# A change to a kernel

A Trainium2 kernel in Tile for eight cores. Each change is traced through the code before it is run; then its result is given, and at the end why.

## The inputs

From the reference program:

~~~python
kernel_name = 'mk_adaln_d1_jaxref_r4_9f0040'
_drawn_inputs = setup_float32
def setup_float32(seed: int=0):
    np.random.seed(seed)
    _w = jnp.asarray
    def _L0_attn_setup():
        import jax, jax.numpy as jnp
        import numpy as np
        D_INNER = 256
        STATE = 16
        DT_RANK = 64
        def _combine(carry, nxt):
            a1, b1 = carry
            a2, b2 = nxt
            return (a1 * a2, a2 * b1 + b2)
        key = jax.random.key(0)
        k_u, k_x, k_dt, k_b = jax.random.split(key, 4)
        u = jax.random.normal(k_u, (2, 512, D_INNER), dtype=jnp.float32)
        A_log = jnp.broadcast_to(jnp.log(jnp.arange(1, STATE + 1, dtype=jnp.float32))[None, :], (D_INNER, STATE))
        W_x = jax.random.normal(k_x, (DT_RANK + 2 * STATE, D_INNER), dtype=jnp.float32) * 0.02
        W_dt = jax.random.normal(k_dt, (D_INNER, DT_RANK), dtype=jnp.float32) * 0.02
        dt_init = jnp.exp(jax.random.uniform(k_b, (D_INNER,), dtype=jnp.float32) * (np.log(0.1) - np.log(0.001)) + np.log(0.001))
        b_dt = dt_init + jnp.log(-jnp.expm1(-dt_init))
        D_param = jnp.ones((D_INNER,), dtype=jnp.float32)
        return {'u': u, 'A_log': A_log, 'W_x': W_x, 'W_dt': W_dt, 'b_dt': b_dt, 'D_param': D_param}
    _L0_attn_in = _L0_attn_setup()
    def _L0_ffn_setup():
        import jax, jax.numpy as jnp
        import numpy as np
        TOP_K = 2
        key = jax.random.key(0)
        k1, k2, k3 = jax.random.split(key, 3)
        B, S, H, E = (4, 512, 256, 8)
        hidden_states = jax.random.normal(k1, (B, S, H), dtype=jnp.float32)
        Wg = jax.random.normal(k2, (H, E), dtype=jnp.float32) * H ** (-0.5)
        We = jax.random.normal(k3, (E, H, H), dtype=jnp.float32) * H ** (-0.5)
        be = jnp.zeros((E, H), dtype=jnp.float32)
        return {'hidden_states': hidden_states, 'Wg': Wg, 'We': We, 'be': be}
    _L0_ffn_in = _L0_ffn_setup()
    _L0_c = _w((lambda *s: np.random.randn(*s).astype(np.float32) * 0.05)(8, 256))
    _L0_wmod = _w((lambda *s: np.random.randn(*s).astype(np.float32) * 0.05)(256, 6 * 256) * 256 ** (-0.5))
    _d = {'L0_attn_u': _L0_attn_in['u'], 'L0_attn_A_log': _L0_attn_in['A_log'], 'L0_attn_W_x': _L0_attn_in['W_x'], 'L0_attn_W_dt': _L0_attn_in['W_dt'], 'L0_attn_b_dt': _L0_attn_in['b_dt'], 'L0_attn_D_param': _L0_attn_in['D_param'], 'L0_ffn_Wg': _L0_ffn_in['Wg'], 'L0_ffn_We': _L0_ffn_in['We'], 'L0_ffn_be': _L0_ffn_in['be'], 'L0_c': _L0_c, 'L0_wmod': _L0_wmod}
    _x0 = _d['L0_attn_u']
    _d['L0_attn_u'] = jax.random.normal(jax.random.fold_in(jax.random.key(0), 1), (8, 1024, 256), dtype=_x0.dtype)
    del _x0
    return _d
def setup_float32(seed=0):
    import zlib
    import numpy as np
    out = dict(_drawn_inputs(seed))
    spreads = {'L0_attn_D_param': (1.0, 0.2), 'L0_ffn_be': (0.0, 0.448)}
    factors = {'L0_attn_A_log': 8.0, 'L0_attn_W_x': 5.976, 'L0_attn_W_dt': 8.0, 'L0_attn_b_dt': 7.774}
    for name, (base, spread) in spreads.items():
        noise = np.random.default_rng([zlib.crc32(name.encode()), seed]).standard_normal(out[name].shape)
        drawn = base * np.exp(spread * noise) if base else spread * noise
        out[name] = jnp.asarray(drawn.astype(out[name].dtype))
    for name, factor in factors.items():
        out[name] = (out[name] * factor).astype(out[name].dtype)
    return out
def setup_inputs():
    return {k: jnp.asarray(v).astype(jnp.bfloat16) for k, v in setup_float32(0).items()}
~~~

## The kernel

This version passes the check below.

~~~python
import concourse.bass as bass
import concourse.tile as tile
from concourse import mybir
F32 = mybir.dt.float32
BF = mybir.dt.bfloat16
A = mybir.ActivationFunctionType
O = mybir.AluOpType
PSUM = bass.MemoryType.PSUM
L, D, N, E = 1024, 256, 16, 8
NB = L // 128
CHUNKS = [(0, 128), (128, 256), (384, 256), (640, 256), (896, 128)]
G0 = 3
MAXCH = 256
LA = 20
PT = mybir.EngineType
def input_shard_spec():
    return {
        "L0_attn_u": (("core_a", "core_b", "hbm"), None, None),
        "L0_c": (("core_a", "core_b", "hbm"), None),
    }
def kernel(tc, ins, outs):
    nc = tc.nc
    out = outs[0]
    V, G, S, T = nc.vector, nc.gpsimd, nc.scalar, nc.tensor
    u_d = ins["L0_attn_u"]
    c_dram = nc.dram_tensor("c_scratch", [16, L], BF)
    dst = [nc.dram_tensor(f"gdst{j}", [8 * 128, CHUNKS[j][1] * 2], BF) for j in range(len(CHUNKS))]
    with (
        tc.tile_pool(name="const", bufs=1) as cp,
        tc.tile_pool(name="apool", bufs=8) as ap_,
        tc.tile_pool(name="bdpool", bufs=4) as bdp,
        tc.tile_pool(name="hpool", bufs=3) as hp,
        tc.tile_pool(name="chpool", bufs=5) as chp,
        tc.tile_pool(name="work", bufs=2) as wp,
        tc.tile_pool(name="small", bufs=3) as sp,
        tc.tile_pool(name="pmm", bufs=1, space=PSUM) as pmm,
        tc.tile_pool(name="pb", bufs=4, space=PSUM) as pbp,
        tc.tile_pool(name="pacc", bufs=2, space=PSUM) as pacc,
        tc.tile_pool(name="pxg", bufs=1, space=PSUM) as pxg,
        tc.manual_schedule(engines={PT.SP}),
    ):
        ccol = cp.tile([128, 2], BF, name="ccol")
        x = cp.tile([128, NB, D], BF, name="x")
        wmod = cp.tile([128, 2, 6 * D], BF, name="wmod")
        wx = cp.tile([96, D], BF, name="wx")
        wdt = cp.tile([128, 2, 64], BF, name="wdt")
        bdt = cp.tile([128, 2], BF, name="bdt")
        alog = cp.tile([128, 2, N], BF, name="alog")
        dpar = cp.tile([128, 2], BF, name="dpar")
        wg = cp.tile([128, 2, E], BF, name="wg")
        we = cp.tile([128, 2, E, D], BF, name="we")
        be = cp.tile([E, D], BF, name="be")
        xv = u_d[0, :, :].rearrange("(c p) d -> p c d", p=128)
        wmv = ins["L0_wmod"][:, :].rearrange("(k p) m -> p k m", p=128)
        wev = ins["L0_ffn_We"][:, :, :].rearrange("e (k p) m -> k p e m", p=128)
        nc.sync.dma_start(ccol[:], ins["L0_c"][0, :].rearrange("(k p) -> p k", p=128))
        S.dma_start(wmod[:, :, 0:768], wmv[:, :, 0:768])
        nc.sync.dma_start(x[:, 0:G0], xv[:, 0:G0])
        S.dma_start(wdt[:], ins["L0_attn_W_dt"][:, :].rearrange("(k p) r -> p k r", p=128))
        nc.sync.dma_start(wx[:], ins["L0_attn_W_x"][:, :])
        nc.sync.dma_start(bdt[:], ins["L0_attn_b_dt"][:].rearrange("(k p) -> p k", p=128))
        nc.sync.dma_start(x[:, G0:NB], xv[:, G0:NB])
        nc.sync.dma_start(alog[:], ins["L0_attn_A_log"][:, :].rearrange("(k p) n -> p k n", p=128))
        nc.sync.dma_start(dpar[:], ins["L0_attn_D_param"][:].rearrange("(k p) -> p k", p=128))
        nc.sync.dma_start(wmod[:, :, 768:1536], wmv[:, :, 768:1536])
        nc.sync.dma_start(we[:, 0], wev[0])
        nc.sync.dma_start(we[:, 1], wev[1])
        nc.sync.dma_start(wg[:], ins["L0_ffn_Wg"][:, :].rearrange("(k p) e -> p k e", p=128))
        nc.sync.dma_start(be[:], ins["L0_ffn_be"][:, :])
        ones = cp.tile([128, 128], BF, name="ones")
        V.memset(ones[:], 1.0)
        ident = cp.tile([128, 128], BF, name="ident")
        G.affine_select(ident[:], ones[:], pattern=[[-1, 128]], compare_op=O.is_equal, fill=0.0,
                        base=0, channel_multiplier=1)
        mhalf = cp.tile([128, NB], F32, name="mhalf")
        V.memset(mhalf[:], -0.5)
        euler = cp.tile([128, 2], F32, name="euler")
        V.memset(euler[:], 2.718281828459045)
        warm = cp.tile([128, 1], F32, name="warm")
        S.activation(warm[:], mhalf[:, 0:1], A.Softplus)
        nct = cp.tile([128, 2], F32, name="nct")
        V.tensor_scalar(nct[:], ccol[:], -80.0, -1.0, op0=O.max, op1=O.mult)
        sig = cp.tile([128, 2], F32, name="sig")
        G.tensor_tensor(sig[:], euler[:], nct[:], op=O.pow)
        mv = cp.tile([128, NB, 2], F32, name="mv")
        vpe = cp.tile([128, NB], F32, name="vpe")
        rs = cp.tile([128, NB], F32, name="rs")
        xh = cp.tile([128, NB, D], BF, name="xh")
        st8 = cp.tile([128, NB, 6], F32, name="st8")
        def ln_stats(c0, c1):
            for c in range(c0, c1):
                V.bn_stats(st8[:, c], x[:, c])
            for c in range(c0, c1):
                V.bn_aggr(mv[:, c], st8[:, c])
            V.tensor_scalar(vpe[:, c0:c1], mv[:, c0:c1, 1], 1e-5, None, op0=O.add)
            G.tensor_tensor(rs[:, c0:c1], vpe[:, c0:c1], mhalf[:, c0:c1], op=O.pow)
        def ln_norm(c0, c1):
            for c in range(c0, c1):
                V.tensor_scalar(xh[:, c], x[:, c], mv[:, c, 0:1], rs[:, c:c + 1], op0=O.subtract, op1=O.mult)
        ln_stats(0, G0)
        V.tensor_scalar(sig[:], sig[:], 1.0, None, op0=O.add)
        V.reciprocal(sig[:], sig[:])
        sil = cp.tile([128, 2], F32, name="sil")
        V.tensor_tensor(sil[:], sig[:], ccol[:], op=O.mult)
        shl = cp.tile([128, 2, 2], BF, name="shl")
        V.tensor_copy(shl[:, :, 0], sil[:])
        V.tensor_tensor(shl[:, :, 1], sil[:], shl[:, :, 0], op=O.subtract)
        wxT = cp.tile([128, 2, 96], BF, name="wxT")
        wdtT = cp.tile([64, 2, 128], BF, name="wdtT")
        mod = cp.tile([128, 5, 2], F32, name="mod")
        def modpart(j0, j1):
            pm = pmm.tile([128, 10, 2], F32, name="pm", tag="pmm")
            for j in range(j0, j1):
                for k in range(2):
                    T.matmul(pm[:, j, :], lhsT=wmod[:, k, j * 128:(j + 1) * 128], rhs=shl[:, k, :],
                             start=(k == 0), stop=(k == 1))
            V.tensor_reduce(mod[:].rearrange("p a b -> p (a b)")[:, j0:j1], pm[:, j0:j1],
                            axis=mybir.AxisListType.X, op=O.add)
        ln_norm(0, G0)
        pt2 = pbp.tile([128, 2, 128], BF, name="ptw2", tag="pb")
        for k in range(2):
            T.transpose(pt2[:64, k, :], wdt[:, k], ident[:])
        modpart(0, 6)
        ca1 = cp.tile([128, 2], F32, name="ca1")
        V.tensor_scalar(ca1[:], mod[:, 1], 1.0, None, op0=O.add)
        sa, sb = mod[:, 0], mod[:, 3]
        uT = cp.tile([128, 2, L], BF, name="uT")
        pxt = []
        for k in range(2):
            pt = pbp.tile([128, G0 * 128], BF, name="pxt", tag="pb")
            for c in range(G0):
                T.transpose(pt[:, c * 128:(c + 1) * 128], xh[:, c, k * 128:(k + 1) * 128], ident[:])
            pxt.append(pt)
        pt = pmm.tile([128, 2, 128], BF, name="ptw", tag="pmm")
        for k in range(2):
            T.transpose(pt[:, k, :96], wx[:, k * 128:(k + 1) * 128], ident[:96, :96])
        for k in range(2):
            S.activation(uT[:, k, 0:G0 * 128], pxt[k][:], A.Identity, scale=ca1[:, k:k + 1], bias=sa[:, k:k + 1])
        V.tensor_copy(wxT[:, :], pt[:, :, :96])
        V.tensor_copy(wdtT[:], pt2[:64])
        bdtf = cp.tile([128, 2], F32, name="bdtf")
        G.tensor_copy(bdtf[:], bdt[:])
        dtrT = cp.tile([96, L], BF, name="dtrT")
        dt = cp.tile([128, 2, L], F32, name="dt")
        dtu = cp.tile([128, 2, L], BF, name="dtu")
        dtuT = cp.tile([128, NB, D], BF, name="dtuT")
        btok = cp.tile([128, NB, N], BF, name="btok")
        An = cp.tile([128, 2, N], F32, name="An")
        def proj(pool, tag, w, c0):
            for o in range(0, w, 512):
                e = min(w, o + 512)
                sl = slice(c0 * 128 + o, c0 * 128 + e)
                pd = pool.tile([96, 512], F32, name="pd", tag=tag)
                for k in range(2):
                    T.matmul(pd[:, :e - o], lhsT=wxT[:, k], rhs=uT[:, k, sl], start=(k == 0), stop=(k == 1))
                S.activation(dtrT[:, sl], pd[:, :e - o], A.Copy)
                nc.sync.dma_start(c_dram[:, sl], dtrT[80:96, sl])
        def btoks(c0, c1, pool, tag):
            pbt = pool.tile([128, 8, N], F32, name="pbt", tag=tag)
            for c in range(c0, c1):
                for k in range(2):
                    T.matmul(pbt[:, c - c0], lhsT=uT[:, k, c * 128:(c + 1) * 128], rhs=wxT[:, k, 64:80],
                             start=(k == 0), stop=(k == 1))
            V.tensor_copy(btok[:, c0:c1], pbt[:, :c1 - c0])
        def deltas(c0, w, k, pool, tag):
            for o in range(0, w, 512):
                e = min(w, o + 512)
                sl = slice(c0 * 128 + o, c0 * 128 + e)
                pt = pool.tile([128, 512], F32, name="pdt", tag=tag)
                T.matmul(pt[:, :e - o], lhsT=wdtT[:, k], rhs=dtrT[0:64, sl], start=True, stop=True)
                S.activation(dt[:, k, sl], pt[:, :e - o], A.Softplus, bias=bdtf[:, k:k + 1])
        def dtus(c0, w, k):
            sl = slice(c0 * 128, c0 * 128 + w)
            V.tensor_tensor(dtu[:, k, sl], dt[:, k, sl], uT[:, k, sl], op=O.mult)
        def dtuTs(c0, c1):
            pt = pmm.tile([128, c1 - c0, 2, 128], BF, name="pdu", tag="pmm")
            for c in range(c0, c1):
                for k in range(2):
                    T.transpose(pt[:, c - c0, k], dtu[:, k, c * 128:(c + 1) * 128], ident[:])
            V.tensor_copy(dtuT[:, c0:c1], pt[:].rearrange("p c k d -> p c (k d)"))
        bdgs = {}
        def mkbdg(c):
            bdg = bdp.tile([128, N, 128], BF, name="bdg", tag="bdg")
            G.affine_select(bdg[:], btok[:, c, :, None].to_broadcast([128, N, 128]),
                            pattern=[[0, N], [-1, 128]], compare_op=O.is_equal, fill=0.0,
                            base=0, channel_multiplier=1)
            bdgs[c] = bdg
        proj(pbp, "pb", G0 * 128, 0)
        btoks(0, G0, pbp, "pb")
        deltas(0, G0 * 128, 0, pbp, "pb")
        deltas(0, G0 * 128, 1, pbp, "pb")
        ga = cp.tile([128, 2], F32, name="ga")
        gq = cp.tile([128, 2], F32, name="gq")
        gd_ = cp.tile([128, 2], F32, name="gd_")
        V.tensor_scalar(gq[:], mod[:, 2], -0.25, None, op0=O.min)
        V.scalar_tensor_tensor(gd_[:], mod[:, 2], 0.25, gq[:], op0=O.max, op1=O.subtract)
        V.scalar_tensor_tensor(gd_[:], mod[:, 2], 0.0, gd_[:], op0=O.is_ge, op1=O.mult)
        V.tensor_tensor(ga[:], gq[:], gd_[:], op=O.add)
        gaD = cp.tile([128, 2], F32, name="gaD")
        V.tensor_tensor(gaD[:], ga[:], dpar[:], op=O.mult)
        S.activation(An[:], alog[:], A.Exp)
        mkbdg(0)
        G.tensor_scalar(An[:], An[:], -1.0, 1.0, op0=O.mult, op1=O.mult)
        ln_stats(G0, 8)
        modpart(6, 10)
        cb1 = cp.tile([128, 2], F32, name="cb1")
        V.tensor_scalar(cb1[:], mod[:, 4], 1.0, None, op0=O.add)
        ln_norm(G0, 8)
        dga = cp.tile([128, 2, 128], BF, name="dga")
        dgD = cp.tile([128, 2, 128], BF, name="dgD")
        srep = cp.tile([128, 2, 2, 128], BF, name="srep")
        for k in range(2):
            G.tensor_scalar(dgD[:, k], ident[:], gaD[:, k:k + 1], 1.0, op0=O.mult, op1=O.mult)
            G.tensor_scalar(dga[:, k], ident[:], ga[:, k:k + 1], 1.0, op0=O.mult, op1=O.mult)
        dtus(0, G0 * 128, 0)
        dtus(0, G0 * 128, 1)
        dtuTs(0, G0)
        gb = cp.tile([128, D], BF, name="gb")
        sbc = cp.tile([128, 2, E, E], BF, name="sbc")
        wes = cp.tile([128, 2, E, D], BF, name="wes")
        wgs = cp.tile([128, 2, E], BF, name="wgs")
        bes = cp.tile([E, D], BF, name="bes")
        lbrow = cp.tile([1, E], BF, name="lbrow")
        def prep_gb():
            pg = pmm.tile([128, D], F32, name="pg", tag="pmm")
            for q in range(4):
                T.matmul(pg[:], lhsT=srep[:, q // 2, q % 2, :], rhs=wmod[:, q // 2, 5 * D:6 * D],
                         start=(q == 0), stop=(q == 3))
            q_ = cp.tile([128, D], F32, name="q_")
            d_ = cp.tile([128, D], F32, name="d_")
            V.tensor_scalar(q_[:], pg[:], -0.25, None, op0=O.min)
            V.scalar_tensor_tensor(d_[:], pg[:], 0.25, q_[:], op0=O.max, op1=O.subtract)
            V.scalar_tensor_tensor(d_[:], pg[:], 0.0, d_[:], op0=O.is_ge, op1=O.mult)
            V.tensor_tensor(gb[:], q_[:], d_[:], op=O.add)
        def prep_srep():
            for k in range(2):
                for i in range(2):
                    G.tensor_scalar(srep[:, k, i, :], ones[:], shl[:, k, i:i + 1], 1.0, op0=O.mult, op1=O.mult)
        def prep_wes(k, i):
            S.activation(wes[:, k, 4 * i:4 * i + 4], we[:, k, 4 * i:4 * i + 4], A.Copy, scale=cb1[:, k:k + 1])
        def prep_wes2(k, i):
            V.tensor_tensor(wes[:, k, 4 * i:4 * i + 4], wes[:, k, 4 * i:4 * i + 4],
                            gb[:, None, :].to_broadcast([128, 4, D]), op=O.mult)
        def prep_bias():
            G.memset(sbc[:], 0.0)
            for e in range(E):
                G.tensor_copy(sbc[:, :, e, e], sb)
            for k in range(2):
                G.tensor_scalar(wgs[:, k], wg[:, k], cb1[:, k:k + 1], 1.0, op0=O.mult, op1=O.mult)
        def prep_bias2():
            pb8 = pmm.tile([E, D], F32, name="pb8", tag="pmm")
            T.matmul(pb8[:], lhsT=ident[0:E, 0:E], rhs=be[:], start=True, stop=False)
            for e in range(E):
                for k in range(2):
                    T.matmul(pb8[:], lhsT=sbc[:, k, e], rhs=we[:, k, e, :], start=False, stop=(e == E - 1 and k == 1))
            V.tensor_tensor(bes[:], pb8[:], gb[0:E, :], op=O.mult)
            plb = pmm.tile([1, E], F32, name="plb", tag="pmm")
            for k in range(2):
                T.matmul(plb[:], lhsT=sbc[:, k, 0, 0:1], rhs=wg[:, k, :], start=(k == 0), stop=(k == 1))
            V.tensor_copy(lbrow[:], plb[:])
        def g1_uT():
            for k in range(2):
                pt = pmm.tile([128, (8 - G0) * 128], BF, name="pxt1", tag="pmm")
                for c in range(G0, 8):
                    T.transpose(pt[:, (c - G0) * 128:(c - G0 + 1) * 128], xh[:, c, k * 128:(k + 1) * 128], ident[:])
                S.activation(uT[:, k, G0 * 128:1024], pt[:], A.Identity, scale=ca1[:, k:k + 1], bias=sa[:, k:k + 1])
        def g1_proj():
            proj(pxg, "pxg", (8 - G0) * 128, G0)
        UT = {128: 0.34, 256: 0.66}
        osb = cp.tile([128, NB, D], BF, name="osb")
        units = []
        for j, (t0, ch) in enumerate(CHUNKS):
            for k in range(2):
                for n in range(N):
                    units.append((j, k, n))
        U = len(units)
        tstart = []
        t = 0.0
        for (j, k, n) in units:
            tstart.append(t)
            t += UT[CHUNKS[j][1]]
        tend = t
        events = {}
        late = []
        def at(time, fn):
            for u in range(U):
                if tstart[u] >= time:
                    events.setdefault(u, []).append((time, fn))
                    return
            late.append((time, fn))
        bfix, atile, pbt_, htile, crept, acct = {}, {}, {}, {}, {}, {}
        hprev = [None, None]
        def emit_exp(u):
            j, k, n = units[u]
            t0, ch = CHUNKS[j]
            if n % 4 == 0:
                a_ = ap_.tile([128, 4 * MAXCH], F32, name="a", tag="a")
                atile[(j, k, n // 4)] = a_
                G.memset(a_[:, 0:4 * ch:ch], 0.0)
            i = n % 4
            S.activation(atile[(j, k, n // 4)][:, i * ch + 1:(i + 1) * ch], dt[:, k, t0 + 1:t0 + ch], A.Exp,
                         scale=An[:, k, n:n + 1])
        def npb_of(j):
            return 512 // CHUNKS[j][1]
        def emit_b(u):
            j, k, n = units[u]
            t0, ch = CHUNKS[j]
            npb = npb_of(j)
            if n % npb:
                return
            if n == 0 and j > 0:
                ea = sp.tile([128, N], F32, name="ea")
                G.tensor_scalar(ea[:], An[:, k], dt[:, k, t0:t0 + 1], 1.0, op0=O.mult, op1=O.mult)
                S.activation(ea[:], ea[:], A.Exp)
                bf = sp.tile([128, N], BF, name="bf")
                G.tensor_tensor(bf[:], ea[:], htile[(j - 1, k)][:, :, CHUNKS[j - 1][1] - 1], op=O.mult)
                bfix[(j, k)] = bf
            pb = pbp.tile([128, npb, ch], F32, name="pb", tag="pb")
            for s in range(ch // 128):
                T.matmul(pb[:, :, s * 128:(s + 1) * 128], lhsT=dtuT[:, t0 // 128 + s, k * 128:(k + 1) * 128],
                         rhs=bdgs[t0 // 128 + s][:, n:n + npb, :], start=True, stop=True, skip_group_check=True)
            if j > 0:
                T.matmul(pb[:, :, 0], lhsT=ident[:], rhs=bfix[(j, k)][:, n:n + npb], start=False, stop=True,
                         skip_group_check=True)
            pbt_[(j, k, n // npb)] = pb
        def emit_crep(j):
            t0, ch = CHUNKS[j]
            crep_ = wp.tile([128, N * MAXCH], BF, name="crep")
            crept[j] = crep_[:, :N * ch].rearrange("p (n l) -> p n l", n=N)
            nc.sync.dma_start(crept[j], c_dram[:, t0:t0 + ch].unsqueeze(0).to_broadcast([128, N, ch]))
        def emit_scan(u):
            j, k, n = units[u]
            t0, ch = CHUNKS[j]
            npb = npb_of(j)
            if n == 0:
                h_ = hp.tile([128, N * MAXCH], BF, name="h", tag="h")
                htile[(j, k)] = h_[:, :N * ch].rearrange("p (n l) -> p n l", n=N)
            if n % npb:
                return
            i = n % 4
            V.tensor_tensor_scan(out=htile[(j, k)][:, n:n + npb].rearrange("p n l -> p (n l)"),
                                 data0=atile[(j, k, n // 4)][:, i * ch:(i + npb) * ch],
                                 data1=pbt_[(j, k, n // npb)][:].rearrange("p n l -> p (n l)"),
                                 initial=0.0, op0=O.mult, op1=O.add)
        chts = {}
        def emit_cmul(j, k, g, eng):
            t0, ch = CHUNKS[j]
            cht_ = chp.tile([128, 4 * MAXCH], BF, name="cht", tag="cht")
            cht = cht_[:, :4 * ch].rearrange("p (n l) -> p n l", n=4)
            eng.tensor_tensor(cht, htile[(j, k)][:, 4 * g:4 * g + 4], crept[j][:, 4 * g:4 * g + 4], op=O.mult)
            chts[(j, k, g)] = cht
        def emit_accinit(j):
            t0, ch = CHUNKS[j]
            c0 = t0 // 128
            acc_ = pacc.tile([128, 2, D], F32, name="acc", tag="acc")
            acct[j] = acc_
            T.matmul(acc_[:, :ch // 128], lhsT=ident[:], rhs=x[:, c0:c0 + ch // 128], start=True, stop=False, skip_group_check=True)
            for s in range(ch // 128):
                acc = acct[j][:, s]
                for k in range(2):
                    T.matmul(acc[:, k * 128:(k + 1) * 128], lhsT=uT[:, k, t0 + s * 128:t0 + (s + 1) * 128],
                             rhs=dgD[:, k], start=False, stop=False, skip_group_check=True)
        def emit_acc(j, k, g):
            t0, ch = CHUNKS[j]
            cht = chts[(j, k, g)]
            for s in range(ch // 128):
                for i in range(4):
                    T.matmul(acct[j][:, s, k * 128:(k + 1) * 128], lhsT=cht[:, i, s * 128:(s + 1) * 128],
                             rhs=dga[:, k], start=False, stop=(g == 3 and i == 3), skip_group_check=True)
        def ffn_events(j, base):
            t0, ch = CHUNKS[j]
            c0, nb = t0 // 128, ch // 128
            R = {}
            def f0():
                st = sp.tile([128, 2, 6], F32, name="st2")
                mv2 = sp.tile([128, 2, 2], F32, name="mv2")
                for s in range(nb):
                    V.bn_stats(st[:, s], acct[j][:, s])
                    V.bn_aggr(mv2[:, s], st[:, s])
                v2 = sp.tile([128, 2], F32, name="v2")
                V.tensor_scalar(v2[:, :nb], mv2[:, :nb, 1], 1e-5, None, op0=O.add)
                r2 = sp.tile([128, 2], F32, name="r2")
                G.tensor_tensor(r2[:, :nb], v2[:, :nb], mhalf[:, :nb], op=O.pow)
                nm = sp.tile([128, 2], F32, name="nm")
                for s in range(nb):
                    G.tensor_scalar(nm[:, s:s + 1], mv2[:, s, 0:1], r2[:, s:s + 1], -1.0, op0=O.mult, op1=O.mult)
                R.update(r2=r2, nm=nm)
            def f1():
                xh2 = wp.tile([128, 2, D], BF, name="xh2")
                for s in range(nb):
                    S.activation(xh2[:, s], acct[j][:, s], A.Identity, scale=R["r2"][:, s:s + 1], bias=R["nm"][:, s:s + 1])
                pt = pmm.tile([128, 2, 2, 128], BF, name="pt2", tag="pmm")
                for s in range(nb):
                    for k in range(2):
                        T.transpose(pt[:, s, k], xh2[:, s, k * 128:(k + 1) * 128], ident[:])
                R.update(xh2=xh2, pt=pt)
            def f2():
                xT = wp.tile([128, 2, 2, 128], BF, name="xT")
                S.activation(xT[:, :nb], R["pt"][:, :nb], A.Copy)
                pl = pmm.tile([128, 2, E], F32, name="pl", tag="pmm")
                for s in range(nb):
                    for k in range(2):
                        T.matmul(pl[:, s], lhsT=xT[:, s, k], rhs=wgs[:, k], start=(k == 0), stop=False)
                    T.matmul(pl[:, s], lhsT=ones[0:1, :], rhs=lbrow[:], start=False, stop=True)
                R.update(pl=pl)
            def f3():
                lg = sp.tile([128, 2, 8], F32, name="lg")
                V.tensor_copy(lg[:, :nb], R["pl"][:, :nb])
                top = sp.tile([128, 2, 8], F32, name="top")
                for s in range(nb):
                    V.max(top[:, s], lg[:, s])
                el = sp.tile([128, 2, 8], F32, name="el")
                V.tensor_tensor(el[:, :nb], lg[:, :nb], top[:, :nb, 0:1].to_broadcast([128, nb, 8]), op=O.subtract)
                S.activation(el[:, :nb], el[:, :nb], A.Exp)
                R.update(lg=lg, top=top, el=el)
            def f4():
                gm = sp.tile([128, 2, 8], F32, name="gm")
                gs = sp.tile([128, 2], F32, name="gs")
                for s in range(nb):
                    V.scalar_tensor_tensor(gm[:, s], R["lg"][:, s], R["top"][:, s, 1:2], R["el"][:, s], op0=O.is_ge,
                                           op1=O.mult, accum_out=gs[:, s:s + 1])
                V.reciprocal(gs[:, :nb], gs[:, :nb])
                gmb = sp.tile([128, 2, 8], BF, name="gmb")
                V.tensor_tensor(gmb[:, :nb], gm[:, :nb], gs[:, :nb, None].to_broadcast([128, nb, 8]), op=O.mult)
                R["gd"] = []
                for s in range(nb):
                    gd = wp.tile([128, E, 128], BF, name="gd")
                    G.affine_select(gd[:], gmb[:, s, :, None].to_broadcast([128, E, 128]), pattern=[[0, E], [-1, 128]],
                                    compare_op=O.is_equal, fill=0.0, base=0, channel_multiplier=1)
                    R["gd"].append(gd)
                pgt = pmm.tile([E, 2, 128], BF, name="pgt", tag="pmm")
                for s in range(nb):
                    T.transpose(pgt[:, s], gmb[:, s], ident[:])
                gT = wp.tile([E, 2, 128], BF, name="gT")
                S.activation(gT[:, :nb], pgt[:, :nb], A.Copy)
                R["gT"] = gT
                R["xg"] = []
            def f5(s, k):
                if k == 0:
                    xg_ = wp.tile([128, 2, E, 128], BF, name="xg")
                    R["xg"].append(xg_)
                for i in range(2):
                    px = pxg.tile([128, 4, 128], F32, name="px", tag="pxg")
                    T.matmul(px[:], lhsT=R["xh2"][:, s, k * 128:(k + 1) * 128],
                             rhs=R["gd"][s][:, 4 * i:4 * i + 4], start=True, stop=True)
                    S.activation(R["xg"][s][:, k, 4 * i:4 * i + 4], px[:], A.Copy)
            def f6(s):
                acc = acct[j][:, s]
                T.matmul(acc, lhsT=R["gT"][:, s], rhs=bes[:], start=False, stop=False, skip_group_check=True)
                for k in range(2):
                    for e in range(E):
                        T.matmul(acc, lhsT=R["xg"][s][:, k, e, :], rhs=wes[:, k, e, :], start=False,
                                 stop=(k == 1 and e == E - 1), skip_group_check=True)
            def f7():
                S.activation(osb[:, c0:c0 + nb], acct[j][:, :nb], A.Copy)
                with tc.collective(replica_groups=[list(range(8))], shared_outs=[dst[j][:, :]], sems=1) as cc:
                    (recv,) = cc.sems
                    inc = cc.remote_dma_broadcast_einops(
                        dst[j][:, :], osb[:, c0:c0 + nb].rearrange("p c d -> p (c d)"), remote_sem=recv,
                        repeat="R p f -> S (R p) f")
                    cc.wait_inc(recv, inc, acquire=[dst[j][:, :]])
                for s in range(nb):
                    nc.sync.dma_start(out[:, t0 + s * 128:t0 + (s + 1) * 128, :],
                                      dst[j][:, s * D:(s + 1) * D].rearrange("(r p) d -> r p d", r=8))
            at(base + 5.0, f0)
            at(base + 7.5, f1)
            at(base + 9.0, f2)
            at(base + 10.5, f3)
            at(base + 11.5, f4)
            tt = base + 14.0
            for s in range(nb):
                at(tt, lambda s=s: f5(s, 0))
                at(tt + 1.4, lambda s=s: f5(s, 1))
                at(tt + 2.8, lambda s=s: f6(s))
                tt += 2.8
            at(tt + 1.5, f7)
        base = 0.0
        for j, (t0, ch) in enumerate(CHUNKS):
            ut = UT[ch]
            for k in range(2):
                for g in range(4):
                    i = 4 * k + g
                    on_v = (i == 3 or i == 7)
                    at(base + (4 * i + 4) * ut, lambda j=j, k=k, g=g, on_v=on_v: emit_cmul(j, k, g, V if on_v else G))
                    at(base + (4 * i + (6 if on_v else 10)) * ut + 0.01, lambda j=j, k=k, g=g: emit_acc(j, k, g))
            at(base + 6 * ut, lambda j=j: emit_accinit(j))
            if j + 1 < len(CHUNKS):
                at(base + (1.0 if j == 0 else 2.0), lambda j=j: emit_crep(j + 1))
                cn, chn = CHUNKS[j + 1]
                for s in range(chn // 128):
                    at(base + (1.0 if j == 0 else (6 + 8 * s) * ut), lambda c=cn // 128 + s: mkbdg(c))
            ffn_events(j, base + 32 * ut)
            base += 32 * ut
        at(0.0, g1_uT)
        at(3.0, g1_proj)
        at(5.0, lambda: btoks(G0, 8, pmm, "pmm"))
        W1 = (8 - G0) * 128
        at(9.0, lambda: deltas(G0, W1, 0, pxg, "pxg"))
        at(9.1, lambda: deltas(G0, W1, 1, pxg, "pxg"))
        def g1_dtu():
            for k in range(2):
                dtus(G0, W1, k)
            dtuTs(G0, 5)
            dtuTs(5, 8)
        at(20.0, g1_dtu)
        at(6.0, prep_srep)
        at(10.0, prep_gb)
        at(8.0, prep_bias)
        for k in range(2):
            for i in range(2):
                at(13.0 + 0.5 * (2 * k + i), lambda k=k, i=i: prep_wes(k, i))
                at(17.0 + 0.5 * (2 * k + i), lambda k=k, i=i: prep_wes2(k, i))
        at(14.0, prep_bias2)
        emit_crep(0)
        for u in range(LA):
            emit_exp(u)
        BL = 5
        for u in range(BL):
            emit_b(u)
        for u in range(U):
            for (_, fn) in sorted(events.get(u, []), key=lambda q: q[0]):
                fn()
            if u + LA < U:
                emit_exp(u + LA)
            if u + BL < U:
                emit_b(u + BL)
            emit_scan(u)
        for (_, fn) in sorted(late, key=lambda q: q[0]):
            fn()
~~~

## The check

Each version is built for the chip and then run in the instruction-level simulator with its race detector on. The run must end, and the outputs must be finite and agree with the reference within bounds. A version can fail by a data race, a semaphore race, a deadlock, NaN or inf, wrong values, a read of memory that it has not written, or a refusal by the build. The simulator fills memory that was never written with NaN and refuses most reads of bytes that still belong to an earlier tile. Tile gives a tile its slot at its first write; tiles of one tag take their slots in the order in which the code first writes them, while other ready work may be reordered; a deadlock over slots is found when the kernel is built.

## Change 1, to the kernel above

~~~diff
--- before.py
+++ after.py
@@ -37,7 +37,7 @@
         tc.tile_pool(name="pb", bufs=4, space=PSUM) as pbp,
         tc.tile_pool(name="pacc", bufs=2, space=PSUM) as pacc,
         tc.tile_pool(name="pxg", bufs=1, space=PSUM) as pxg,
-        tc.manual_schedule(engines={PT.SP}),
+        tc.manual_schedule(engines={PT.PE, PT.Activation, PT.DVE, PT.Pool, PT.SP}),
     ):
         ccol = cp.tile([128, 2], BF, name="ccol")
         x = cp.tile([128, NB, D], BF, name="x")
@@ -288,7 +288,7 @@
                     events.setdefault(u, []).append((time, fn))
                     return
             late.append((time, fn))
-        bfix, atile, pbt_, htile, crept, acct = {}, {}, {}, {}, {}, {}
+        eat, bfix, atile, pbt_, htile, crept, acct = {}, {}, {}, {}, {}, {}, {}
         hprev = [None, None]
         def emit_exp(u):
             j, k, n = units[u]
@@ -297,6 +297,11 @@
                 a_ = ap_.tile([128, 4 * MAXCH], F32, name="a", tag="a")
                 atile[(j, k, n // 4)] = a_
                 G.memset(a_[:, 0:4 * ch:ch], 0.0)
+            if n == 0 and j > 0:
+                ea = sp.tile([128, N], F32, name="ea")
+                V.tensor_scalar(ea[:], An[:, k], dt[:, k, t0:t0 + 1], None, op0=O.mult)
+                S.activation(ea[:], ea[:], A.Exp)
+                eat[(j, k)] = ea
             i = n % 4
             S.activation(atile[(j, k, n // 4)][:, i * ch + 1:(i + 1) * ch], dt[:, k, t0 + 1:t0 + ch], A.Exp,
                          scale=An[:, k, n:n + 1])
@@ -309,11 +314,9 @@
             if n % npb:
                 return
             if n == 0 and j > 0:
-                ea = sp.tile([128, N], F32, name="ea")
-                G.tensor_scalar(ea[:], An[:, k], dt[:, k, t0:t0 + 1], 1.0, op0=O.mult, op1=O.mult)
-                S.activation(ea[:], ea[:], A.Exp)
+                ea = eat[(j, k)]
                 bf = sp.tile([128, N], BF, name="bf")
-                G.tensor_tensor(bf[:], ea[:], htile[(j - 1, k)][:, :, CHUNKS[j - 1][1] - 1], op=O.mult)
+                V.tensor_tensor(bf[:], ea[:], htile[(j - 1, k)][:, :, CHUNKS[j - 1][1] - 1], op=O.mult)
                 bfix[(j, k)] = bf
             pb = pbp.tile([128, npb, ch], F32, name="pb", tag="pb")
             for s in range(ch // 128):
@@ -367,7 +370,7 @@
                 for i in range(4):
                     T.matmul(acct[j][:, s, k * 128:(k + 1) * 128], lhsT=cht[:, i, s * 128:(s + 1) * 128],
                              rhs=dga[:, k], start=False, stop=(g == 3 and i == 3), skip_group_check=True)
-        def ffn_events(j, base):
+        def ffn_events(j, base, tail):
             t0, ch = CHUNKS[j]
             c0, nb = t0 // 128, ch // 128
             R = {}
@@ -377,10 +380,14 @@
                 for s in range(nb):
                     V.bn_stats(st[:, s], acct[j][:, s])
                     V.bn_aggr(mv2[:, s], st[:, s])
+                R.update(mv2=mv2)
                 v2 = sp.tile([128, 2], F32, name="v2")
                 V.tensor_scalar(v2[:, :nb], mv2[:, :nb, 1], 1e-5, None, op0=O.add)
                 r2 = sp.tile([128, 2], F32, name="r2")
                 G.tensor_tensor(r2[:, :nb], v2[:, :nb], mhalf[:, :nb], op=O.pow)
+                R.update(r2=r2)
+                if tail:
+                    return
                 nm = sp.tile([128, 2], F32, name="nm")
                 for s in range(nb):
                     G.tensor_scalar(nm[:, s:s + 1], mv2[:, s, 0:1], r2[:, s:s + 1], -1.0, op0=O.mult, op1=O.mult)
@@ -388,7 +395,12 @@
             def f1():
                 xh2 = wp.tile([128, 2, D], BF, name="xh2")
                 for s in range(nb):
-                    S.activation(xh2[:, s], acct[j][:, s], A.Identity, scale=R["r2"][:, s:s + 1], bias=R["nm"][:, s:s + 1])
+                    if tail:
+                        V.tensor_scalar(xh2[:, s], acct[j][:, s], R["mv2"][:, s, 0:1], R["r2"][:, s:s + 1],
+                                        op0=O.subtract, op1=O.mult)
+                    else:
+                        S.activation(xh2[:, s], acct[j][:, s], A.Identity, scale=R["r2"][:, s:s + 1],
+                                     bias=R["nm"][:, s:s + 1])
                 pt = pmm.tile([128, 2, 2, 128], BF, name="pt2", tag="pmm")
                 for s in range(nb):
                     for k in range(2):
@@ -403,6 +415,13 @@
                         T.matmul(pl[:, s], lhsT=xT[:, s, k], rhs=wgs[:, k], start=(k == 0), stop=False)
                     T.matmul(pl[:, s], lhsT=ones[0:1, :], rhs=lbrow[:], start=False, stop=True)
                 R.update(pl=pl)
+                if tail:
+                    R["z"] = []
+                    for q in range(4):
+                        z = pbp.tile([128, 2, D], F32, name="z", tag="pb")
+                        for k in range(2):
+                            T.matmul(z[:], lhsT=xT[:, 0, k], rhs=wes[:, k, 2 * q:2 * q + 2], start=(k == 0), stop=(k == 1))
+                        R["z"].append(z)
             def f3():
                 lg = sp.tile([128, 2, 8], F32, name="lg")
                 V.tensor_copy(lg[:, :nb], R["pl"][:, :nb])
@@ -423,7 +442,10 @@
                 gmb = sp.tile([128, 2, 8], BF, name="gmb")
                 V.tensor_tensor(gmb[:, :nb], gm[:, :nb], gs[:, :nb, None].to_broadcast([128, nb, 8]), op=O.mult)
                 R["gd"] = []
-                for s in range(nb):
+                R["gmf"] = gm
+                if tail:
+                    V.tensor_scalar(gm[:, 0], gm[:, 0], gs[:, 0:1], None, op0=O.mult)
+                for s in range(0 if tail else nb):
                     gd = wp.tile([128, E, 128], BF, name="gd")
                     G.affine_select(gd[:], gmb[:, s, :, None].to_broadcast([128, E, 128]), pattern=[[0, E], [-1, 128]],
                                     compare_op=O.is_equal, fill=0.0, base=0, channel_multiplier=1)
@@ -435,6 +457,19 @@
                 S.activation(gT[:, :nb], pgt[:, :nb], A.Copy)
                 R["gT"] = gT
                 R["xg"] = []
+            def f5t():
+                acc = acct[j][:, 0]
+                T.matmul(acc, lhsT=R["gT"][:, 0], rhs=bes[:], start=False, stop=True, skip_group_check=True)
+                cur = acc
+                for e in range(E):
+                    if e == E - 1:
+                        nxt = osb[:, c0]
+                    else:
+                        ysum = wp.tile([128, D], F32, name="ysum")
+                        nxt = ysum[:]
+                    V.scalar_tensor_tensor(nxt, R["z"][e // 2][:, e % 2], R["gmf"][:, 0, e:e + 1], cur,
+                                           op0=O.mult, op1=O.add)
+                    cur = nxt
             def f5(s, k):
                 if k == 0:
                     xg_ = wp.tile([128, 2, E, 128], BF, name="xg")
@@ -452,7 +487,8 @@
                         T.matmul(acc, lhsT=R["xg"][s][:, k, e, :], rhs=wes[:, k, e, :], start=False,
                                  stop=(k == 1 and e == E - 1), skip_group_check=True)
             def f7():
-                S.activation(osb[:, c0:c0 + nb], acct[j][:, :nb], A.Copy)
+                if not tail:
+                    S.activation(osb[:, c0:c0 + nb], acct[j][:, :nb], A.Copy)
                 with tc.collective(replica_groups=[list(range(8))], shared_outs=[dst[j][:, :]], sems=1) as cc:
                     (recv,) = cc.sems
                     inc = cc.remote_dma_broadcast_einops(
@@ -462,25 +498,29 @@
                 for s in range(nb):
                     nc.sync.dma_start(out[:, t0 + s * 128:t0 + (s + 1) * 128, :],
                                       dst[j][:, s * D:(s + 1) * D].rearrange("(r p) d -> r p d", r=8))
+            if tail:
+                for fn in (f0, f1, f2, f3, f4, f5t, f7):
+                    late.append((base + 50.0, fn))
+                return
             at(base + 5.0, f0)
-            at(base + 7.5, f1)
-            at(base + 9.0, f2)
-            at(base + 10.5, f3)
-            at(base + 11.5, f4)
-            tt = base + 14.0
+            at(base + 8.0, f1)
+            at(base + 10.0, f2)
+            at(base + 12.0, f3)
+            at(base + 13.5, f4)
+            tt = base + 16.0
             for s in range(nb):
                 at(tt, lambda s=s: f5(s, 0))
-                at(tt + 1.4, lambda s=s: f5(s, 1))
-                at(tt + 2.8, lambda s=s: f6(s))
-                tt += 2.8
-            at(tt + 1.5, f7)
+                at(tt + 1.5, lambda s=s: f5(s, 1))
+                at(tt + 3.0, lambda s=s: f6(s))
+                tt += 3.0
+            at(tt + 2.5, f7)
         base = 0.0
         for j, (t0, ch) in enumerate(CHUNKS):
             ut = UT[ch]
             for k in range(2):
                 for g in range(4):
                     i = 4 * k + g
-                    on_v = (i == 3 or i == 7)
+                    on_v = i in (2, 5, 7)
                     at(base + (4 * i + 4) * ut, lambda j=j, k=k, g=g, on_v=on_v: emit_cmul(j, k, g, V if on_v else G))
                     at(base + (4 * i + (6 if on_v else 10)) * ut + 0.01, lambda j=j, k=k, g=g: emit_acc(j, k, g))
             at(base + 6 * ut, lambda j=j: emit_accinit(j))
@@ -489,41 +529,43 @@
                 cn, chn = CHUNKS[j + 1]
                 for s in range(chn // 128):
                     at(base + (1.0 if j == 0 else (6 + 8 * s) * ut), lambda c=cn // 128 + s: mkbdg(c))
-            ffn_events(j, base + 32 * ut)
+            ffn_events(j, base + 32 * ut, j == len(CHUNKS) - 1)
             base += 32 * ut
-        at(0.0, g1_uT)
-        at(3.0, g1_proj)
-        at(5.0, lambda: btoks(G0, 8, pmm, "pmm"))
         W1 = (8 - G0) * 128
-        at(9.0, lambda: deltas(G0, W1, 0, pxg, "pxg"))
-        at(9.1, lambda: deltas(G0, W1, 1, pxg, "pxg"))
         def g1_dtu():
             for k in range(2):
                 dtus(G0, W1, k)
             dtuTs(G0, 5)
             dtuTs(5, 8)
-        at(20.0, g1_dtu)
-        at(6.0, prep_srep)
-        at(10.0, prep_gb)
-        at(8.0, prep_bias)
+        at(2.0, prep_srep)
+        at(8.0, g1_uT)
+        at(10.0, g1_proj)
+        at(11.5, lambda: btoks(G0, 8, pmm, "pmm"))
+        at(9.0, prep_bias)
+        at(13.0, prep_gb)
         for k in range(2):
             for i in range(2):
-                at(13.0 + 0.5 * (2 * k + i), lambda k=k, i=i: prep_wes(k, i))
-                at(17.0 + 0.5 * (2 * k + i), lambda k=k, i=i: prep_wes2(k, i))
-        at(14.0, prep_bias2)
+                at(11.5 + 0.5 * (2 * k + i), lambda k=k, i=i: prep_wes(k, i))
+                at(16.0 + 0.5 * (2 * k + i), lambda k=k, i=i: prep_wes2(k, i))
+        at(15.0, lambda: deltas(G0, W1, 0, pxg, "pxg"))
+        at(15.1, lambda: deltas(G0, W1, 1, pxg, "pxg"))
+        at(18.5, prep_bias2)
+        at(25.0, g1_dtu)
         emit_crep(0)
         for u in range(LA):
             emit_exp(u)
-        BL = 5
-        for u in range(BL):
+        banks = [u for u in range(U) if units[u][2] % npb_of(units[u][0]) == 0]
+        for u in banks[:3]:
             emit_b(u)
+        nb_ = 3
         for u in range(U):
+            if u in banks and nb_ < len(banks):
+                emit_b(banks[nb_])
+                nb_ += 1
             for (_, fn) in sorted(events.get(u, []), key=lambda q: q[0]):
                 fn()
             if u + LA < U:
                 emit_exp(u + LA)
-            if u + BL < U:
-                emit_b(u + BL)
             emit_scan(u)
         for (_, fn) in sorted(late, key=lambda q: q[0]):
             fn()
~~~

### Trace

1. The diff, hunk by hunk.
 - `manual_schedule` now names PE, Activation, DVE, Pool and SP, so all five keep written order.
 - `ea` moves from `emit_b` to `emit_exp` through the new dict `eat`, and its multiply and `bf`'s go from G to V.
 - `ffn_events` gains `tail`, true only for j=4 (nb=1).
 - Tail `f0` stops after `r2`, and tail `f1` normalises on V.
 - Tail `f2` adds four `z` tiles under tag `pb`.
 - Tail `f4` scales `gm` in place and skips `gd`.
 - New `f5t` writes `osb[:, c0]` on V, and tail `f7` skips its copy.
 - FFN and preparation times move, and cmuls i=2,5,7 go to V.
 - PSUM banks are emitted three ahead by bank, not five units ahead.

2. With written order on every engine, a tile whose slot is freed only by a later-written reader could block its queue. Tag `pb` has 4 slots. Banks 0,1,2 are emitted before the loop. At u=0 bank 3 is emitted and `emit_scan(0)` frees bank 0; at u=4 bank 4 takes that slot. A middle trip holds the bank about to be scanned plus three, which is 4. At the end `nb_ < len(banks)` stops emission. Chunk 4's last bank is scanned before `late` runs, so the four `z` tiles (2×256×4 = 2048 B, one bank each) find free slots.

3. Does bank lookahead read anything not yet written? Chunk starts are 0, 10.88, 32.0, 53.12 and 74.24, ending at 85.12.
 - Chunk 1's first bank is emitted at u=20 (6.8); `mkbdg(1)` and `mkbdg(2)` come at 1.0, and `dtuTs(0, G0)` before the loop.
 - Chunk 2's first bank is three banks before the end of chunk 1, at its unit 26 (28.04). `g1_dtu` at 25.0 lands on unit 22, `mkbdg(3)` at 14.84 and `mkbdg(4)` at 20.12, after `btoks` at 11.5.
 - `ea` and the exps of chunk 2 begin at u=44 (18.8); `deltas` at 15.0 and 15.1 precede them.
 - `bf` of (j,1) reads `htile[(j-1,1)]`, fully scanned in the previous chunk.
 `eat[(j,k)]` is always filled 20 units ahead, at least 8 units before its use, and `ea` has 3 slots with at most two live.

4. Tag `pmm` has one slot, and `f1`'s `pt2` is read in `f2`, whose `pl` is read in `f3`. Any other pmm user between them could be a cycle. Chunk 0's events in chunk 1 units: `prep_bias2` (18.5) is unit 12, `f1` (18.88) unit 13, `f2` unit 16, `f3` unit 19, `f4` unit 21, `g1_dtu` unit 22. Nothing falls between. `g1_uT` (8.0), `btoks` (11.5) and `prep_gb` (13.0) each finish with the tile locally. Chunk 3's `f2` is at 84.24 and its `f3` at 86.24 in `late`; the tail functions at 135.12 follow. No cycle here.

5. Tag `acc` has two slots. Chunk 2's `f7` is now at 53.12+16+6+2.5 = 77.62 (unit 10 of chunk 4), while `emit_accinit(4)` is at 74.24+2.04 = 76.28 (unit 6 or 7). So PE stops at acc 4 until ACT's later-written copy out of acc 2. Does that copy need PE work written after `accinit(4)`?
 - The final matmuls of acc 2 are in `f6(1)` at 75.12, earlier on PE.
 - ACT's exps before unit 10 need `a` memsets on G. The one at u=8 takes the slot of chunk 3's last `a` tile, already scanned.
 - G's cmul at unit 8 needs the scan at unit 4, whose bank was emitted in chunk 3; its `cht` slot comes from chunk 3's i=4, accumulated in chunk 3.
 - V's scan at unit 8 uses a bank emitted in chunk 3 as well.
 No member waits on the stalled PE; it is a stall, not a deadlock. Chunk 3's accinit (57.08) sorts after chunk 1's `f7` (56.5).

6. Remaining slots. `hpool`: (j,1) reuses (j-1,0), whose cmuls ended a chunk half earlier. `cht`: slot i is reused at (4i+24)·ut, after the accumulation at (4i+10)·ut at latest. `bdg`, `crep`, `gd` and `xg` all have their last readers written before reuse. `ysum` with 2 slots: term e reads e-1 and writes e, so the tile from e-2 is finished. The collective's internal engine choices are not printed and carry no weight.

7. Moved preparations: `prep_srep` 2.0, `prep_bias` 9.0, `prep_wes` 11.5–13.0, `prep_gb` 13.0, `prep_wes2` 16.0–17.5, `prep_bias2` 18.5. First uses are `f2` at 20.88 and `f6` at 29.88. `g1_proj` at 10.0 writes `c_dram` before `emit_crep(2)` at 12.88, a tracked read after write. All closed.

8. Tail arithmetic. `z` is normalised x times `wes`, which holds the scale and `gb`; `gmf` is the normalised gate; `bes` enters through `gT`. Summed with `acc`, the mathematics equals `f5`/`f6`. `gmb` is made before `gm` is scaled again, so nothing is normalised twice.

9. Operand legality in `f5t`. `cur = acc` is `acct[4][:, 0]`, from `pacc`, a PSUM pool. At e=0 the instruction is `V.scalar_tensor_tensor(nxt, R["z"][e // 2][:, e % 2], R["gmf"][:, 0, e:e + 1], cur, ...)`. Its first tensor is `z[0][:, 0]`, also PSUM from `pb`. Is one of the two only a pointer scalar? No: the scalar is `gmf` in SBUF, and both [128,256] operands are tensor streams. The Trainium skill's PSUM page allows a VectorE instruction at most one tensor input from PSUM; with two, the second is read as zeros and no error is raised. From e=1 on, `cur` is `ysum` in SBUF, which is legal.

10. Consequence: at e=0 `acc` would read as 0, so the last chunk loses residual, attention branch and bias; `osb[:, 7]` would hold only the gated expert sum. The values are finite but far off for tokens 896–1023 of every batch. Elsewhere the code keeps one side in SBUF, as `prep_gb` does with `q_`.

11. Weighing. Slots, order and sources close, including the `acc` stall. The one fault is the double PSUM operand, met in the tail on every schedule. By the stated behaviour it gives wrong numbers silently; a builder check could instead refuse it, or the simulator might not model it. The forecast is wrong values.

Verdict before the run: it gives wrong values (chance of passing: 36 in 100).

### Result

The version was refused by the build.

~~~text
AssertionError: scalar_tensor_tensor: in0 and in1 cannot both be in PSUM; an instruction reads at most one non-scalar input from PSUM (copy one to SBUF first)
~~~

## Trying a fix

Step 9 found this: in `f5t` at e=0, in0 of `scalar_tensor_tensor` is `R["z"][0][:, 0]` from `pbp` and in1 is `cur = acc` from `pacc`, both PSUM. The build refuses what step 10 expected as silent wrong values. The repair can supply `acc` from SBUF; no other printed Vector instruction pairs two PSUM tensors.

~~~diff
--- before.py
+++ after.py
@@ -461,5 +461,7 @@
                 acc = acct[j][:, 0]
                 T.matmul(acc, lhsT=R["gT"][:, 0], rhs=bes[:], start=False, stop=True, skip_group_check=True)
-                cur = acc
+                base_sum = wp.tile([128, D], F32, name="ysum")
+                V.tensor_copy(base_sum[:], acc)
+                cur = base_sum[:]
                 for e in range(E):
                     if e == E - 1:
~~~

The copy follows the bias matmul, so it carries the residual, attention branch and bias in float32; e=0 then has one PSUM tensor, as e=1 to 7 have. The copy shares the two `ysum` slots: the tile of e=1 takes the copy's slot after e=0 has read it. Space does not grow. The remaining risk is a deadlock or race from written order on five engines, including around the collective; the `acc` stall of step 5 holds on recount, so passing is likelier. Chance of passing: 77 in 100.

The patched version passed the check.

The run confirms that the assertion is gone and that no check of this kernel reports a second fault; the patched version was not run on a chip. The patch cures the fault for the check. It gives up no part of the change: the tail sum stays on V. It adds one V copy, which every `ysum` step waits for. No other printed place needs mending.

## Why change 1 failed

The deciding rule is the builder's own limit on tensor inputs from PSUM, which the Trainium skill's PSUM page also states for VectorE. Before the change the last chunk used `f6`, where TensorE added the expert terms inside `acc`, and `f7` read `acc` through a one-input ScalarE copy. No Vector instruction took `acc` together with another PSUM tensor.

On a chip. The build refuses this version, so no program exists and nothing reaches a chip.

The trace in hindsight. Step 9 found the operand pair. Step 10's "at e=0 `acc` would read as 0" follows the skill's account of an instruction that runs, but this instruction never ran, so the step does not describe the outcome. Step 11 went wrong where it ranked wrong numbers, given silently, above a refusal. The skill's statement that no error is reported describes execution; the trace let it outweigh a refusal by the builder, which step 11 had itself named as possible.

The check as printed lists "a refusal by the build" among the ways to fail, and building comes before any value exists. Both operands' memory spaces are visible while the kernel is built, since `pacc` and `pb` are declared with `space=PSUM`. An illegal operand pair therefore pointed to a refusal first. That this particular builder asserts on it is known only from the message.

A recount of chunk starts, bank lookahead, `pmm` order and the `acc` stall (77.62 against 76.28) gives the trace's numbers again. Step 6's "a chunk half earlier" is too short: the last cmul of (j-1,0) falls at unit 16 of chunk j-1 and the first scan of (j,1) at unit 16 of chunk j, a whole chunk later, so its conclusion stands. The patched version keeps those schedules and passed.

To carry over. When a change feeds a PSUM accumulator into a VectorE instruction with two tensor inputs, resolve every operand to its pool on the first trip of a chained loop, where the starting value may lie in a different memory from later ones. Where two tensor inputs are in PSUM, forecast this builder's refusal, not a computed result.
